# A change to a kernel

A Trainium2 kernel in raw Bass. Each change is traced through the code before it is run; then its result is given, and at the end why.

## The inputs

From the reference program:

~~~python
kernel_name = 'mk_decoder_preln_d2_seqx_r4_13de55'
~~~

The reference program's inputs, by name, type and shape:

~~~text
x: float32 [2, 512, 256]
ctx_1024: float32 [2, 1024, 256]
L0_attn_Wq: float32 [256, 256]
L0_attn_bq: float32 [256]
L0_attn_Wk: float32 [256, 256]
L0_attn_bk: float32 [256]
L0_attn_Wv: float32 [256, 256]
L0_attn_bv: float32 [256]
L0_attn_Wo: float32 [256, 256]
L0_attn_bo: float32 [256]
L0_xattn_Wq: float32 [256, 256]
L0_xattn_bq: float32 [256]
L0_xattn_Wk: float32 [256, 256]
L0_xattn_bk: float32 [256]
L0_xattn_Wv: float32 [256, 256]
L0_xattn_bv: float32 [256]
L0_xattn_Wo: float32 [256, 256]
L0_xattn_bo: float32 [256]
L0_ffn_gate_w: float32 [256, 8]
L0_ffn_w_gate: float32 [8, 256, 512]
L0_ffn_w_up: float32 [8, 256, 512]
L0_ffn_w_down: float32 [8, 512, 256]
L0_ffn_ws_gate: float32 [256, 512]
L0_ffn_ws_up: float32 [256, 512]
L0_ffn_ws_down: float32 [512, 256]
L1_attn_Wqkv: float32 [256, 768]
L1_attn_Wout: float32 [256, 256]
L1_xattn_Wq: float32 [256, 512]
L1_xattn_Wk: float32 [256, 512]
L1_xattn_Wv: float32 [256, 512]
L1_xattn_Wo: float32 [512, 256]
L1_xattn_bo: float32 [256]
L1_ffn_W1: float32 [8, 256, 1024]
L1_ffn_b1: float32 [8, 1024]
L1_ffn_W2: float32 [8, 1024, 256]
L1_ffn_b2: float32 [8, 256]
~~~

## The kernel

This version passes the check below. Parts that the changes do not touch are left out, as marked.

~~~python
import numpy as np
from contextlib import ExitStack, contextmanager
import concourse.bass as bass
from concourse import mybir
FP32 = mybir.dt.float32
BF16 = mybir.dt.bfloat16
FP32R = mybir.dt.float32r
I32 = mybir.dt.int32
U32 = mybir.dt.uint32
ALU = mybir.AluOpType
ACT = mybir.ActivationFunctionType
AX = mybir.AxisListType
P = 128
B, S, E = 2, 512, 256
# ... lines 15 to 18 left out
CT = CTX // P
KE = E // P
H, D = 16, 16
G = H // 4
# ... lines 23 to 26 left out
ROWS = D * len(Q_ROWS)
MAX_ROWS = 2
# ... lines 29 to 33 left out
class Scope:
# ... lines 35 to 40 left out
    def sem(self, name):
        s = self.ctx.enter_context(self.nc.semaphore(f"{self.tag}_{name}"))
        self.sems.append(s)
        return s
@contextmanager
def stage(nc, tag):
    with ExitStack() as ctx:
        s = Scope(nc, ctx, tag)
        yield s
        for sem in s.sems:
            nc.gpsimd.sem_clear(sem)
# ... lines 52 to 63 left out
def chain_of(engine, sem):
    n = [0]
    def link(ins):
        n[0] += 1
        ins.then_inc(sem, 1)
        engine.wait_ge(sem, n[0])
    return link
def stage_setup(nc, A, R):
    with stage(nc, "setup") as s:
        ctx_tok = s.sb("ctx_tok", [P, B * CT, E])
        tp = [s.ps(f"tp{i}") for i in range(4)]
        x_in, ctx_in, w_in = s.sem("x_in"), [s.sem(f"ctx_in{b}") for b in range(B)], s.sem("w_in")
        ident_step, ident_ready = s.sem("ident_step"), s.sem("ident_ready")
        transposed, evacuated = s.sem("transposed"), s.sem("evacuated")
        made, high_done = s.sem("made"), s.sem("high_done")
        with nc.Block() as block:
            @block.sync
            def _(sp):
                sp.dma_start(R.x[:, :, :], A["x"].rearrange("b (t p) e -> p (b t) e", p=P)).then_inc(x_in, 16)
                for b in range(B):
                    sp.dma_start(ctx_tok[:, b * CT:(b + 1) * CT, :],
                                 A["ctx_1024"][b].rearrange("(t p) e -> p t e", p=P)).then_inc(ctx_in[b], 16)
                sp.dma_start(R.rope[:, :, :, :], A["rope"].rearrange("c (t p) d -> p c t d", p=P)).then_inc(w_in, 16)
                sp.wait_ge(w_in, 16)
                sp.wait_ge(x_in, 16)
            @block.gpsimd
            def _(pool):
# ... lines 91 to 93 left out
                nc.gpsimd.memset(R.window[:, :, :], 0.0).then_inc(ident_step, 1)
# ... lines 95 to 98 left out
                nc.gpsimd.affine_select(out=R.window[:, 0, 0:P], in_=R.window[:, 0, 0:P], compare_op=ALU.is_ge,
                                        fill=NEG, base=0, pattern=[[1, P]], channel_multiplier=-1).then_inc(made, 1)
                nc.gpsimd.affine_select(out=R.window[:, 0, P:2 * P], in_=R.window[:, 0, P:2 * P],
                                        compare_op=ALU.is_gt, fill=NEG, base=0, pattern=[[-1, P]],
                                        channel_multiplier=1).then_inc(made, 1)
                nc.gpsimd.affine_select(out=R.window[:, 1, 0:P], in_=R.window[:, 1, 0:P], compare_op=ALU.is_gt,
                                        fill=NEG, base=0, pattern=[[1, P]], channel_multiplier=-1).then_inc(made, 1)
                nc.gpsimd.affine_select(out=R.window[:, 1, P:2 * P], in_=R.window[:, 1, P:2 * P],
# ... lines 107 to 112 left out
            def _(pe):
                pe.wait_ge(ident_ready, 1)
                for n, (b, k, q) in enumerate(banks):
# ... lines 116 to 123 left out
            def _(dve):
                for n, (b, k, q) in enumerate(banks):
                    dve.wait_ge(high_done, n + 1)
                    part = R.ctxT[:, k, b * CTX + q * 512:b * CTX + (q + 1) * 512]
                    nc.vector.tensor_tensor(part.lo, tp[n % 4][:, :], part.hi.bitcast(FP32), ALU.subtract)\
                        .then_inc(evacuated, 1)
            @block.scalar
            def _(act):
                nc.scalar.preload_act_table_set(TABLE_SET)
                for n, (b, k, q) in enumerate(banks):
# ... lines 134 to 136 left out
def stage_norm(nc, R, tag, loads=(), padded=None, splits=()):
    with stage(nc, tag) as s:
# ... lines 139 to 142 left out
        step, var_ready, rs_step, rs_ready = s.sem("step"), s.sem("var"), s.sem("rs_step"), s.sem("rs")
        normed, transposed, high_done, evac = s.sem("normed"), s.sem("transposed"), s.sem("high_done"), s.sem("evac")
        w_high, w_low = s.sem("w_high"), s.sem("w_low")
        weights_in, zeroed = s.sem("weights_in"), s.sem("zeroed")
        banks = [(k, q) for q in range(NT // 4) for k in range(KE)]
        with nc.Block() as block:
            @block.gpsimd
            def _(pool):
                if padded is not None:
                    nc.gpsimd.memset(padded[:, :, :], 0.0).then_inc(zeroed, 1)
            @block.sync
            def _(sp):
                if padded is not None:
                    sp.wait_ge(zeroed, 1)
                for dst, src in loads:
                    sp.dma_start(dst, src, allow_slow_non_contiguous=True).then_inc(weights_in, 16)
                if loads:
                    sp.wait_ge(weights_in, 16 * len(loads))
            @block.vector
            def _(dve):
# ... lines 163 to 172 left out
                link(nc.vector.tensor_tensor(a[:, :], r[:, :], r[:, :], ALU.mult))
                link(nc.vector.tensor_tensor(a[:, :], a[:, :], ve[:, :], ALU.mult))
                link(nc.vector.tensor_scalar(a[:, :], a[:, :], -0.5, 1.5, ALU.mult, ALU.add))
                link(nc.vector.tensor_tensor(r[:, :], r[:, :], a[:, :], ALU.mult))
                link(nc.vector.scalar_tensor_tensor(out=nb[:, :], in0=mv[:, :, 0], scalar=-1.0, in1=r[:, :],
                                                    op0=ALU.mult, op1=ALU.mult))
                for t in range(NT):
                    nc.vector.tensor_scalar(R.xn[:, t, :], R.x[:, t, :], r[:, t:t + 1], nb[:, t:t + 1],
                                            ALU.mult, ALU.add).then_inc(normed, 1)
                for n, (k, q) in enumerate(banks):
                    dve.wait_ge(high_done, n + 1)
                    part = R.xnT[:, k, q * 512:(q + 1) * 512]
                    nc.vector.tensor_tensor(part.lo, tp[n][:, :], part.hi.bitcast(FP32), ALU.subtract).then_inc(evac, 1)
                for i, (full, part) in enumerate(splits):
                    dve.wait_ge(w_high, i + 1)
                    nc.vector.tensor_tensor(part.lo, full, part.hi.bitcast(FP32), ALU.subtract).then_inc(w_low, 1)
            @block.scalar
            def _(act):
# ... lines 191 to 195 left out
                for n, (k, q) in enumerate(banks):
# ... lines 197 to 204 left out
            def _(pe):
                for n, (k, q) in enumerate(banks):
# ... lines 207 to 211 left out
def stage_project(nc, R, tag, m, kind, wq, wk, wv, bq=None, bk=None, bv=None):
# ... lines 213 to 219 left out
    with stage(nc, f"{tag}p") as s:
# ... lines 221 to 230 left out
        tok_mm, tok_evac, tok_ready = s.sem("tok_mm"), s.sem("tok_evac"), s.sem("tok_ready")
        aux_used, ss_ready, norm_step, norm_ready = (s.sem(n) for n in ("aux_used", "ss_ready", "norm_step", "norm_ready"))
        v_mm, v_evac = s.sem("v_mm"), s.sem("v_evac")
        feat_ready, high_ready, rest_ready, rest_used = (s.sem(n) for n in ("feat", "high", "rest", "rest_used"))
        dve_step, middle_ready, stored, ones, reduced = (s.sem(n) for n in (
# ... lines 236 to 239 left out
        with nc.Block() as block:
            @block.tensor
            def _(pe):
# ... lines 243 to 262 left out
                for n, (b, which, mt, c) in enumerate(chunks):
# ... lines 264 to 281 left out
            def _(act):
                nc.scalar.preload_act_table_set(TABLE_SET)
                if kind == "yat":
# ... lines 285 to 288 left out
                for n, chunk in enumerate(chunks):
                    bias = {"q": bq, "k": bk}[chunk[1]] if cross else None
                    act.wait_ge(feat_ready, n + 1)
                    if bias is None:
                        nc.scalar.activation(part_of(chunk, 0), feat[n % 4][:, :], ACT.Copy).then_inc(high_ready, 1)
                    else:
                        nc.scalar.activation(part_of(chunk, 0), feat[n % 4][:, :], ACT.Identity,
                                             bias=bias[:, chunk[2]:chunk[2] + 1]).then_inc(high_ready, 1)
            @block.vector
            def _(dve):
                link = chain_of(dve, dve_step)
                heads = lambda ap: ap.rearrange("p (h d) -> p h d", d=D)
                def value(n):
# ... lines 302 to 304 left out
                    for i in range(2):
                        if bv is not None:
# ... lines 307 to 310 left out
                if kind == "yat":
# ... lines 312 to 327 left out
                    for n in range(n_tok):
                        nc.vector.tensor_tensor(heads(qk[:, n, :]), heads(qk[:, n, :]),
                                                lns[:, n, :].unsqueeze(2).broadcast_to([P, H, D]), ALU.mult)\
                            .then_inc(tok_ready, 1)
                if kind == "rope":
                    half = D // 2
                    for n in range(n_tok):
# ... lines 335 to 340 left out
                        nc.vector.tensor_tensor(a, ps, table(0, 0, D), ALU.mult)
                        nc.vector.tensor_tensor(r[:, :, 0:half], ps[:, :, half:D], table(1, 0, half), ALU.mult)
                        nc.vector.tensor_tensor(r[:, :, half:D], ps[:, :, 0:half], table(1, half, D), ALU.mult)\
# ... lines 344 to 346 left out
                for n, chunk in enumerate(chunks):
                    bias = {"q": bq, "k": bk}[chunk[1]] if cross else None
# ... lines 349 to 351 left out
                    nc.vector.scalar_tensor_tensor(
                        out=rest[:, n % 2, :], in0=feat[n % 4][:, :],
                        scalar=0.0 if bias is None else bias[:, chunk[2]:chunk[2] + 1],
                        in1=part_of(chunk, 0), op0=ALU.add, op1=ALU.subtract).then_inc(rest_ready, 1)
# ... lines 356 to 361 left out
            def _(pool):
                for n in range(n_tok):
                    pool.wait_ge(tok_evac, n + 1)
                    if kind == "yat":
                        if n >= 4:
                            pool.wait_ge(reduced, n - 3)
                        nc.gpsimd.tensor_tensor(aux[:, n % 4, :], qk[:, n, :], qk[:, n, :], ALU.mult).then_inc(aux_used, 1)
                    else:
                        nc.gpsimd.tensor_tensor(qk[:, n, :], qk[:, n, :], aux[:, n % 4, :], ALU.add).then_inc(tok_ready, 1)
                for n, chunk in enumerate(chunks):
                    pool.wait_ge(middle_ready, n + 1)
                    nc.gpsimd.tensor_tensor(part_of(chunk, 2), rest[:, n % 2, :], part_of(chunk, 1), ALU.subtract)\
                        .then_inc(rest_used, 1)
            @block.sync
            def _(sp):
                done = n_dma = 0
                for b in range(B):
                    for comp, scratch, n in ((qc, m.q_dram[b], KE), (kc, m.k_dram[b], KE * keys // 512)):
                        done += n
                        sp.wait_ge(rest_used, done)
                        for part in range(PARTS):
                            sp.dma_start(scratch[part].rearrange("(k p) t -> p k t", p=P), comp[:, part, b, :, :])\
                                .then_inc(stored, 16)
                            n_dma += 1
                sp.wait_ge(stored, 16 * n_dma)
def stage_attend(nc, R, tag, m, kind):
    yat, window = kind == "yat", kind == "rope"
    kt_n = CT if kind == "cross" else ST
    keys = kt_n * P
    GR = B * G
    QPG = 1 if window else kt_n // 2
    UPG = 4 * QPG
    units = GR * UPG
    cols = 7 * P if window else 1024
    rows = ROWS if yat else ROWS + MAX_ROWS
    PR = 8
    NS, NA = (3, 2) if yat else (2, 1)
    AHEAD = 2 if window else 1
    MU = 8 if window else 32
    LAG = 6 if yat else 4
    base = [2 * P * t for t in range(ST)]
    width = [2 * P] * (ST - 1) + [P]
    loads_per_group = len(Q_ROWS) + len(K_ROWS)
    with stage(nc, f"{tag}a") as s:
        qst = s.sb("qst", [ROWS + MAX_ROWS, H, S], BF16)
        kst = s.sb("kst", [ROWS + MAX_ROWS, H, keys], BF16)
        probs = s.sb("probs", [P, PR, 1024])
        lnb = s.sb("lnb", [P, 3, 1024]) if yat else None
        den, rec, accs = (s.sb(n, [P, 2, 512]) for n in ("den", "rec", "accs"))
        sc = [s.ps(f"sc{i}", [P, 1024]) for i in range(NS)]
        acc = [s.ps(f"acc{i}") for i in range(NA)]
        if not yat:
            side_ps = [s.ps(f"side{i}") for i in range(3)]
            mx = s.sb("mx", [P, 2, ST, 4, 2])
            mxm = s.sb("mxm", [P, 2, ST, 4])
# ... lines 417 to 428 stand in the diff
        def side_tasks(u):
# ... lines 430 to 443 stand in the diff
                def load(gr):
                    b, g = divmod(gr, G)
                    if b:
                        sp.wait_ge(scores_ready, UPG * (gr - G + 1))
                    for rows_of, dram, stack in ((Q_ROWS, m.q_dram, qst), (K_ROWS, m.k_dram, kst)):
                        for i, part in enumerate(rows_of):
                            sp.dma_start(stack[D * i:D * (i + 1), 4 * g:4 * g + 4, :],
                                         dram[b][part, 4 * D * g:4 * D * (g + 1), :].rearrange("(h d) t -> d h t", d=D))\
# ... lines 452 to 458 stand in the diff
                        sp.dma_start(qst[ROWS + i:ROWS + i + 1, 4 * g:4 * g + 4, :], neg[:, i, :])\
                            .then_inc(placed[gr % 2], 16)
                for gr in range(G):
                    load(gr)
                if not yat:
                    for gr in range(AHEAD):
                        place(gr)
                for gr in range(GR):
                    if not yat and not window and gr + AHEAD < GR:
                        place(gr + AHEAD)
                    if gr + G < GR:
                        load(gr + G)
                    if window and gr + AHEAD < GR:
                        place(gr + AHEAD)
            @block.gpsimd
            def _(pool):
                nc.gpsimd.memset(m.vaug[:, :, :, D:VW], 1.0).then_inc(ones, 1)
# ... lines 476 to 481 stand in the diff
                    pe.wait_ge(stack_in[gr % G], 16 * loads_per_group * (gr // G + 1))
                def side(n):
                    kind, gr, i = order[n]
                    ps = side_ps[n % 3]
                    if n >= 3:
                        pe.wait_ge(side_done, n - 2)
                    if kind == "rows":
                        pe.wait_ge(max_done, gr + 1)
                        for t in range(ST):
                            last = nc.tensor.transpose(ps[0:4, t * P:(t + 1) * P], mxm[:, gr % 2, t, :], R.ident[:, :])
                        last.then_inc(side_mm, 1)
                        return
                    if i == 0:
                        stacks(gr)
                    if window:
                        h, half = 4 * (gr % G) + i // 2, i % 2
                        for t in (2 * half, 2 * half + 1):
                            lo = 0 if t else P
                            out = ps[:, 2 * P * (t % 2) + lo:2 * P * (t % 2 + 1)]
                            nc.tensor.matmul(out, R.ident_b[:, :], R.window[:, 1, lo:], start=True, stop=False)
                            last = nc.tensor.matmul(out, qst[0:ROWS, h, t * P:(t + 1) * P],
                                                    kst[0:ROWS, h, (t - 1) * P + lo:(t + 1) * P],
                                                    start=False, stop=True)
                    else:
                        h, qt, half = 4 * (gr % G) + i // 8, i // 2 % 4, i % 2
                        last = nc.tensor.matmul(ps[:, :], qst[0:ROWS, h, qt * P:(qt + 1) * P],
                                                kst[0:ROWS, h, half * 512:(half + 1) * 512], start=True, stop=True)
                    last.then_inc(side_mm, 1)
                def scores(u, half):
                    gr, kp = u // UPG, u % UPG // 4
                    h, ps = 4 * (gr % G) + u % 4, sc[u % NS]
                    if u % UPG == 0 and half == 0:
                        stacks(gr)
                        if not yat:
# ... lines 516 to 522 stand in the diff
                            nc.tensor.matmul(out, R.ident_b[:, :], R.window[:, 0, 0:width[t]], start=True, stop=False)
                            last = nc.tensor.matmul(out, kst[0:rows, h, t * P:(t + 1) * P],
                                                    qst[0:rows, h, t * P:t * P + width[t]], start=False, stop=True)
                    else:
                        kt = 2 * kp + half
                        last = nc.tensor.matmul(ps[:, half * 512:(half + 1) * 512], kst[0:rows, h, kt * P:(kt + 1) * P],
                                                qst[0:rows, h, :], start=True, stop=True)
                    if half == 1:
                        last.then_inc(scores_ready, 1)
                def pv(quad, piece):
# ... lines 533 to 539 stand in the diff
                    out, last = acc[gr % NA], None
                    if window:
                        for kt in ([piece] if piece == 0 else [piece - 1, piece]):
                            at = base[kt] + (P if kt < piece else 0)
                            for j in range(4):
                                last = nc.tensor.matmul(
                                    out[VW * j:VW * (j + 1), piece * P:(piece + 1) * P],
                                    m.vaug[:, b * kt_n + kt, 4 * g + j, :], probs[:, (4 * quad + j) % PR, at:at + P],
                                    start=kt == max(piece - 1, 0), stop=kt == piece)
                    else:
                        i, kt = piece // 2, 2 * kp + piece // 2
                        for j in (2 * (piece % 2), 2 * (piece % 2) + 1):
                            last = nc.tensor.matmul(
                                out[VW * j:VW * (j + 1), :], m.vaug[:, b * kt_n + kt, 4 * g + j, :],
                                probs[:, (4 * quad + j) % PR, i * 512:(i + 1) * 512],
                                start=kt == 0, stop=kt == kt_n - 1)
                    if piece == 3:
                        last.then_inc(pv_done, 1)
                for n in range(len(before)):
                    side(n)
                n = len(before)
                for u in range(units + LAG):
                    due = len(side_tasks(u))
                    for piece in range(3):
                        if piece < 2 and u < units:
                            scores(u, piece)
                        if piece == 2 and u >= LAG:
                            pv((u - LAG) // 4, (u - LAG) % 4)
                        for _ in range((due + 2 - piece) // 3):
                            side(n)
                            n += 1
            @block.scalar
            def _(act):
                nc.scalar.preload_act_table_set(TABLE_SET)
                def weights(u):
                    act.wait_ge(scores_ready, u + 1)
                    if u >= PR:
                        act.wait_ge(pv_done, (u - PR) // 4 + 1)
                    nc.scalar.activation(probs[:, u % PR, 0:cols], sc[u % NS][:, 0:cols], ACT.Exp,
                                         scale=float(D) ** -0.5).then_inc(probs_ready, 1)
# ... lines 580 to 590 stand in the diff
                    act.wait_ge(den_ln, gr + 1)
                    nc.scalar.activation(rec[:, gr % 2, :], rec[:, gr % 2, :], ACT.Exp, scale=-1.0).then_inc(den_rec, 1)
                for u in range(units):
                    if yat:
# ... lines 595 to 602 stand in the diff
                link = chain_of(dve, step)
                def side(n):
                    kind, gr, i = order[n]
                    ps, out = side_ps[n % 3], mx[:, gr % 2]
                    dve.wait_ge(side_mm, n + 1)
                    if kind == "rows":
                        if gr >= 1:
                            dve.wait_ge(placed[(gr - 1) % 2], 16 * MAX_ROWS * ((gr - 1) // 2 + 1))
                        high, mid = (neg[:, i, :] for i in range(MAX_ROWS))
# ... lines 612 to 620 stand in the diff
                        if half == 0:
                            nc.vector.tensor_reduce(out=out[:, 0, j, 0:1], in_=ps[:, P:2 * P], op=ALU.max, axis=AX.X)
                            ins = nc.vector.tensor_reduce(out=out[:, 1, j, 0:1], in_=ps[:, 2 * P:4 * P], op=ALU.max,
                                                          axis=AX.X)
                        else:
                            ins = nc.vector.tensor_reduce(out=out[:, 2:4, j, 0],
                                                          in_=ps[:, :].rearrange("p (t k) -> p t k", t=2),
                                                          op=ALU.max, axis=AX.X)
                    else:
                        ins = nc.vector.tensor_reduce(out=out[:, i // 2 % 4, i // 8, i % 2:i % 2 + 1], in_=ps[:, :],
                                                      op=ALU.max, axis=AX.X)
                    ins.then_inc(side_done, 1)
                    if i == MU - 1:
                        dve.wait_ge(side_done, n + 1)
                        if window:
                            nc.vector.tensor_copy(mxm[:, gr % 2], mx[:, gr % 2, :, :, 0]).then_inc(max_done, 1)
                        else:
# ... lines 638 to 647 stand in the diff
                                                   in1=lnb[:, u % 3, :], op0=ALU.add, op1=ALU.mult).then_inc(probs_ready, 1)
                def sums_before(gr):
                    a, d = accs[:, gr % 2, :], den[:, gr % 2, :]
                    dve.wait_ge(pv_done, (gr + 1) * QPG)
                    nc.vector.tensor_copy(a, acc[gr % NA][:, :]).then_inc(acc_free, 1)
                    dve.wait_ge(acc_free, gr + 1)
                    if yat:
                        link(nc.vector.stream_shuffle(d, a, [D + i % D for i in range(VW)]))
                        nc.vector.tensor_scalar_add(d, d, 1e-6).then_inc(den_ready, 1)
                    else:
                        nc.vector.stream_shuffle(d, a, [D + i % D for i in range(VW)]).then_inc(den_ready, 1)
                def sums_after(gr):
                    a, d, r = accs[:, gr % 2, :], den[:, gr % 2, :], rec[:, gr % 2, :]
                    dve.wait_ge(den_rec, gr + 1)
                    link(nc.vector.tensor_tensor(d, d, r, ALU.mult))
                    link(nc.vector.scalar_tensor_tensor(out=d, in0=d, scalar=-2.0, in1=r, op0=ALU.add, op1=ALU.mult))
                    nc.vector.scalar_tensor_tensor(out=m.outT[gr // G][:, gr % G, :], in0=a, scalar=-1.0, in1=d,
                                                   op0=ALU.mult, op1=ALU.mult)
                for n in range(len(before)):
                    side(n)
                n = len(before)
                sums_due = None
# ... lines 670 to 681 stand in the diff
                        n += 1
                    if sums_due is not None:
                        sums_after(sums_due)
                        sums_due = None
                sums_before(GR - 1)
                sums_after(GR - 1)
def stage_out(nc, R, tag, outT, w, bias):
    with stage(nc, f"{tag}o") as s:
        ps = [s.ps(f"y{i}") for i in range(NT)]
        ready, added = s.sem("ready"), s.sem("added")
        with nc.Block() as block:
            @block.tensor
            def _(pe):
                for t in range(NT):
                    b, at = t // ST, t % ST * P
                    for g in range(G):
                        last = nc.tensor.matmul(ps[t][:, 0:E], outT[b][:, g, at:at + P], w[:, g, :],
                                                start=g == 0, stop=bias is None and g == G - 1)
                    if bias is not None:
                        last = nc.tensor.matmul(ps[t][:, 0:E], R.ones_row[:, :], bias[:, :], start=False, stop=True)
                    last.then_inc(ready, 1)
            @block.vector
            def _(dve):
                for t in range(NT):
                    dve.wait_ge(ready, t + 1)
                    nc.vector.tensor_tensor(R.x[:, t, :], R.x[:, t, :], ps[t][:, 0:E], ALU.add).then_inc(added, 1)
def attention16(nc, A, R, tag, kind, wq, wk, wv, wo, bq=None, bk=None, bv=None, bo=None):
    keys = CTX if kind == "cross" else S
    with ExitStack() as ctx:
        m = Resident()
        def sb(name, shape, dt=FP32, ctx=ctx):
            return ctx.enter_context(nc.sbuf_tensor(f"{tag}_{name}", shape, dt))
        m.vaug = sb("vaug", [P, B * keys // P, H, VW])
        m.outT = [R.xn[:, :, :].rearrange("p (g a) e -> p g (a e)", g=G), sb("out1", [P, G, S])[:, :, :]]
        m.q_dram, m.k_dram = ([nc.dram_tensor(f"{tag}_{n}_parts{b}", (PARTS, E, t), BF16, kind="Internal").ap()
                               for b in range(B)] for n, t in (("q", S), ("k", keys)))
        w_out = sb("wo", [P, G, E])
        wo_j = wo.rearrange("(g j d) n -> j d g n", g=G, j=4)
        loads = [(w_out[VW * j:VW * j + D, :, :], wo_j[j]) for j in range(4)]
        b_out = None
        if bo is not None:
            b_out = sb("bo", [1, E])
            loads.append((b_out[:, :], bo.rearrange("(a n) -> a n", a=1)))
        with ExitStack() as projection:
            w = [Pair(*(sb(n + part, [P, KE, E], FP32R, projection) for part in "hl")) for n in ("wq", "wk", "wv")]
            bias = []
            for n, a in (("bq", bq), ("bk", bk)):
                t = None
                if a is not None:
                    t = sb(n, [P, KE] if kind == "cross" else [P, E], FP32, projection)
                    loads.append((t[:, :], a.rearrange("(m p) -> p m", p=P) if kind == "cross" else a.partition_broadcast(P)))
                bias.append(t)
            if bv is not None:
                bias.append(sb("bv", [P, E], FP32, projection))
                loads.append((bias[2][:, :], bv.partition_broadcast(P)))
# ... lines 737 to 741 left out
            stage_project(nc, R, tag, m, kind, *w, *bias)
        stage_attend(nc, R, tag, m, kind)
        stage_out(nc, R, tag, m.outT, w_out, b_out)
def stage_wide(nc, R, wq, wk, wv, w_out, b_out):
    HP = H1 // 2
    PAIRS = B * HP
    units = PAIRS * CT
    RP, PR, LAG = 3, 3, 2
    CQ = CTX // 512
    def side_tasks(p, i):
# ... lines 752 to 754 left out
        if p + 1 < PAIRS:
            out += [("max", p + 1, k) for k in range(16 * i // 5, 16 * (i + 1) // 5) if i < 5]
            if i == 6:
                out.append(("rows", p + 1, 0))
        if p // 2 + 1 < PAIRS // 2:
            out += [("v", p // 2 + 1, 2 * (p % 2) + k) for k, at in enumerate((5, 7)) if i == at]
# ... lines 761 to 765 left out
    before = [("q", 0, 0), ("k", 0, 0), ("k", 0, 1)] + [("max", 0, i) for i in range(8)]
    before += [("q", 1, 0), ("k", 1, 0), ("k", 1, 1)] + [("max", 0, i) for i in range(8, 16)]
    before += [("v", 0, i) for i in range(2)] + [("rows", 0, 0)] + [("v", 0, i) for i in range(2, 4)]
    behind = [("den", PAIRS - 1, 0)] + [("out", 1, i) for i in range(ST)]
    order = before + [t for p in range(PAIRS) for i in range(CT) for t in side_tasks(p, i)] + behind
    number = {t: n for n, t in enumerate(order)}
    with stage(nc, "c") as s:
# ... lines 773 to 775 left out
        probs = s.sb("probs", [P, PR, 1024])
# ... lines 777 to 782 left out
        sc = [s.ps(f"sc{i}", [P, 1024]) for i in range(2)]
        side_ps = [s.ps(f"side{i}") for i in range(2)]
        acc, sums = s.ps("acc"), s.ps("sums")
        side_mm, side_done, high_done = s.sem("side_mm"), s.sem("side_done"), s.sem("high_done")
        twin_done = s.sem("twin_done")
        scores_ready, probs_ready, pv_done, summed = (s.sem(n) for n in ("scores_ready", "probs_ready", "pv_done", "summed"))
        acc_copied, den_ln, den_rec, divided = (s.sem(n) for n in ("acc_copied", "den_ln", "den_rec", "divided"))
        pads, max_done, step = s.sem("pads"), s.sem("max_done"), s.sem("step")
# ... lines 791 to 794 left out
        with nc.Block() as block:
            @block.gpsimd
            def _(pool):
# ... lines 798 to 805 left out
                for u in range(units):
# ... lines 807 to 809 left out
                    pool.wait_ge(probs_ready, u + 1)
# ... lines 811 to 815 left out
                    nc.gpsimd.tensor_tensor(out, probs[:, (u - 1) % PR, :] if kt == 1 else out, probs[:, u % PR, :],
                                            ALU.add).then_inc(summed, 1)
            @block.tensor
            def _(pe):
                def side(n):
                    kind, p, i = order[n]
                    ps = side_ps[n % 2]
                    if n >= 2:
                        pe.wait_ge(side_done, n - 1)
# ... lines 825 to 836 left out
                    if kind == "max":
                        slot, qt, c = p % RP * 2 + i // 8, i // 2 % 4, i % 2
                        pe.wait_ge(side_done, number["k", p, 1] + 1)
# ... lines 840 to 842 left out
                    if kind == "rows":
                        pe.wait_ge(max_done, p + 1)
# ... lines 845 to 861 left out
                    last.then_inc(side_mm, 1)
                def scores(u, j):
                    p, kt = u // CT, u % CT
                    if kt == 0 and j == 0:
                        pe.wait_ge(side_done, number["rows", p, 0] + 1)
                        pe.wait_ge(pads, 1 + 4 * RP)
                    if u >= 2 and j == 0:
                        pe.wait_ge(probs_ready, u - 1)
                    slot, out = p % RP * 2 + j, sc[u % 2][:, j * 512:(j + 1) * 512]
# ... lines 871 to 874 left out
                def pv(u):
                    p, kt = u // CT, u % CT
                    pe.wait_ge(probs_ready, u + 1)
                    if kt == 0:
                        if p >= 1:
                            pe.wait_ge(acc_copied, p)
                        pe.wait_ge(side_done, number["v", p // 2, 3] + 1)
                    for j in range(2):
                        at = (2 * (p % 2) + j) * D1
                        last = nc.tensor.matmul(acc[D1 * j:D1 * (j + 1), :], v[:, p // 2 % 2, kt, at:at + D1],
                                                probs[:, u % PR, j * 512:(j + 1) * 512], start=kt == 0, stop=kt == CT - 1)
                    last.then_inc(pv_done, 1)
# ... lines 887 to 890 left out
                for u in range(units + LAG):
                    due = len(side_tasks(u // CT, u % CT)) if u < units else 0
                    for piece in range(3):
                        if piece < 2 and u < units:
# ... lines 895 to 900 left out
                for n in range(n, len(order)):
                    side(n)
            @block.scalar
            def _(act):
                nc.scalar.preload_act_table_set(TABLE_SET)
                copies = [0]
                def side(n):
                    kind, p, i = order[n]
                    if kind == "den":
                        act.wait_ge(side_done, n + 1)
# ... lines 911 to 913 left out
                    if kind in "qk":
                        act.wait_ge(side_mm, n + 1)
# ... lines 916 to 933 left out
                for u in range(units):
                    act.wait_ge(scores_ready, u + 1)
                    if u >= PR:
                        act.wait_ge(pv_done, u - PR + 1)
                        act.wait_ge(summed, sums_with(u - PR))
                    nc.scalar.activation(probs[:, u % PR, :], sc[u % 2][:, :], ACT.Exp, scale=float(D1) ** -0.5)\
                        .then_inc(probs_ready, 1)
# ... lines 941 to 943 left out
                for n in range(n, len(order)):
                    side(n)
            @block.vector
            def _(dve):
                link = chain_of(dve, step)
                highs = [0]
                def side(n):
                    kind, p, i = order[n]
                    ps = side_ps[n % 2]
                    dve.wait_ge(side_mm, n + 1)
                    if kind in "qk":
                        highs[0] += 1
                        dve.wait_ge(high_done, highs[0])
                        for j in range(2):
# ... lines 958 to 963 left out
                            last = nc.vector.tensor_tensor(low, ps[own, :], high.bitcast(FP32), ALU.subtract)
                    if kind == "v":
                        if p >= 2:
                            dve.wait_ge(pv_done, 2 * CT * (p - 1))
# ... lines 968 to 972 left out
                    if kind == "rows":
                        dve.wait_ge(pads, 1 + 4 * RP)
                        for j in range(2):
                            row = D1 * (1 - j)
                            last = nc.vector.tensor_scalar(q2[row:row + 1, p % RP * 2 + j, :], ps[row:row + 1, :], -1.0,
                                                           None, ALU.mult)
# ... lines 979 to 983 left out
                    last.then_inc(side_done, 1)
                    if kind == "max" and i == 15:
                        dve.wait_ge(side_done, n + 1)
                        nc.vector.tensor_tensor(mxm[:, p % 2], mx[:, p % 2, :, :, 0], mx[:, p % 2, :, :, 1], ALU.max)\
                            .then_inc(max_done, 1)
                def copy_acc(p):
                    dve.wait_ge(pv_done, CT * (p + 1))
# ... lines 991 to 993 left out
                def divide(p):
# ... lines 995 to 997 left out
                    link(nc.vector.tensor_tensor(d, d, r, ALU.mult))
                    link(nc.vector.scalar_tensor_tensor(out=d, in0=d, scalar=-2.0, in1=r, op0=ALU.add, op1=ALU.mult))
                    nc.vector.scalar_tensor_tensor(out=outT[:, p % HP, :], in0=acc_s[:, :], scalar=-1.0, in1=d,
                                                   op0=ALU.mult, op1=ALU.mult).then_inc(divided, 1)
# ... lines 1002 to 1004 left out
                for u in range(units):
# ... lines 1006 to 1016 left out
                for n in range(n + 1, len(order)):
# ... lines 1018 to 1031 left out
def route_top2(nc, R, s, m, gate_w, block):
# ... lines 1033 to 1038 left out
    ready, shifted, exps, iota_done, step = (s.sem(n) for n in ("r_logits", "r_shifted", "r_exps", "r_iota", "r_step"))
    bc = lambda ap: ap.broadcast_to([P, NT, NE])
    @block.tensor
    def _(pe):
# ... lines 1043 to 1046 left out
        last.then_inc(ready, 1)
# ... lines 1048 to 1055 left out
    def _(dve):
        link = chain_of(dve, step)
        v = nc.vector
        dve.wait_ge(ready, 1)
        link(v.tensor_reduce(out=col[:, :, 0], in_=logits[:, :, :], op=ALU.max, axis=AX.X))
        v.tensor_tensor(e[:, :, :], logits[:, :, :], bc(col[:, :, :]), ALU.subtract).then_inc(shifted, 1)
# ... lines 1062 to 1064 left out
        link(v.tensor_tensor(e[:, :, :], e[:, :, :], bc(col[:, :, :]), ALU.mult))
# ... lines 1066 to 1075 left out
        link(v.tensor_tensor(top[:, :, :], top[:, :, :], bc(col[:, :, :]), ALU.mult))
# ... lines 1077 to 1081 left out
        link(v.tensor_tensor(m.we[:, :, :], m.we[:, :, :], bc(top[:, :, 0:1]), ALU.mult))
        link(v.tensor_tensor(we2[:, :, :], we2[:, :, :], bc(top[:, :, 1:2]), ALU.mult))
        link(v.tensor_tensor(m.we[:, :, :], m.we[:, :, :], we2[:, :, :], ALU.add))
def route_hash(nc, R, s, m, block):
# ... lines 1086 to 1089 left out
    iota_done, step = s.sem("h_iota"), s.sem("h_step")
    b1_t, b1_ready, wt_mm, wt_done = (s.sem(n) for n in ("h_b1t", "h_b1", "h_wt_mm", "h_wt"))
    tp = s.ps("b1_tp")
    wps = s.ps("wt_ps", [NE, N])
    routed = s.sem("h_routed")
# ... lines 1095 to 1098 left out
    def _(pe):
        rows = m.b1_rows.shape[0]
        nc.tensor.transpose(tp[:, 0:rows], m.b1_rows[:, :], R.ident[0:rows, 0:rows]).then_inc(b1_t, 1)
# ... lines 1102 to 1106 left out
    def _(dve):
# ... lines 1108 to 1116 left out
        link(v.tensor_tensor(c[:, :, :], a[:, :, :], c[:, :, :], ALU.mult))
        link(v.tensor_tensor(a[:, :, :], r[:, :, :], sm[:, :, :], ALU.is_lt))
        link(v.tensor_tensor(r[:, :, :], r[:, :, :], c[:, :, :], ALU.subtract))
        link(v.tensor_scalar(c[:, :, :], sm[:, :, :], 0.0, None, ALU.is_lt))
        link(v.tensor_tensor(c[:, :, :], a[:, :, :], c[:, :, :], ALU.mult))
# ... lines 1122 to 1126 left out
        for i, out in enumerate((m.we, we2)):
# ... lines 1128 to 1133 left out
        v.tensor_scalar(m.we[:, :, :], m.we[:, :, :], 0.5, None, ALU.mult).then_inc(routed, 1)
# ... lines 1135 to 1137 left out
def stage_experts(nc, R, m, tag, experts, hid, gated):
    HT = hid // P
    n_w = 3 if gated else 2
    slot_w = n_w * KE * hid
    CH = N // 512
    units = [(e, c) for e in range(len(experts)) for c in range(CH)]
    with stage(nc, tag) as s:
# ... lines 1145 to 1152 left out
        w_in, w_high, w_low, hid_done, h_high = (s.sem(n) for n in ("w_in", "w_high", "w_low", "hid_done", "h_high"))
        first_ready, act_done, h_done, y_ready, y_added = (s.sem(n) for n in (
# ... lines 1155 to 1160 left out
        with nc.Block() as block:
            @block.sync
            def _(sp):
                for e, (*drams, _) in enumerate(experts):
                    if e >= 1:
                        sp.wait_ge(w_low, e)
                    at = 0
                    for src in drams:
                        n = src.shape[0] * src.shape[1] // P
                        sp.dma_start(wfull[:, at:at + n].rearrange("p (k n) -> p k n", n=src.shape[1]),
# ... lines 1171 to 1173 left out
            def _(pe):
                def first(n):
                    e, c = units[n]
# ... lines 1177 to 1189 left out
                def second(n):
                    e, c = units[n]
# ... lines 1192 to 1201 left out
                for n in range(len(units) + 1):
                    if n < len(units):
# ... lines 1204 to 1206 left out
                if not gated:
                    for t in range(NT):
                        u = 4 * len(units) + t
# ... lines 1210 to 1213 left out
            def _(act):
# ... lines 1215 to 1228 left out
                for n, (e, c) in enumerate(units):
                    for i in range(HT):
# ... lines 1231 to 1236 left out
                        else:
                            if u >= 3:
                                act.wait_ge(h_done, u - 2)
                            nc.scalar.activation(hid_t[:, u % 3, :], up[u % 3][:, :], ACT.Relu,
                                                 bias=m.b1[:, e * HT + i:e * HT + i + 1]).then_inc(hid_done, 1)
# ... lines 1242 to 1245 left out
                high_part(len(units) * HT - 1)
            @block.vector
            def _(dve):
                def low_weights(e):
                    dve.wait_ge(w_high, e + 1)
                    nc.vector.tensor_tensor(wslot.lo[:, e % 2, :], wfull[:, :], wslot.hi[:, e % 2, :].bitcast(FP32),
                                            ALU.subtract).then_inc(w_low, 1)
                def low_part(u):
                    n, i = u // HT, u % HT
                    dve.wait_ge(h_high, u + 1)
                    nc.vector.tensor_tensor(hT.lo[:, n % 2, i, :], hid_t[:, u % 3, :],
                                            hT.hi[:, n % 2, i, :].bitcast(FP32), ALU.subtract).then_inc(h_done, 1)
                def residual(n):
                    e, c = units[n]
                    column = experts[e][-1]
                    for t in range(4):
# ... lines 1262 to 1264 left out
                        if column is None:
                            nc.vector.tensor_tensor(x, down[u % 2][:, 0:E], x, ALU.add).then_inc(y_added, 1)
                        else:
                            nc.vector.scalar_tensor_tensor(out=x, in0=down[u % 2][:, 0:E],
                                                           scalar=m.we[:, 4 * c + t, column:column + 1], in1=x,
                                                           op0=ALU.mult, op1=ALU.add).then_inc(y_added, 1)
                low_weights(0)
                for n in range(len(units) + 1):
                    if n < len(units):
                        for i in range(HT):
                            u = n * HT + i
                            if gated:
# ... lines 1277 to 1279 left out
                                nc.vector.tensor_tensor(hid_t[:, u % 3, :], act_t[:, u % 3, :], up[u % 3][:, :], ALU.mult)\
# ... lines 1281 to 1283 left out
                            e, c = units[n]
# ... lines 1285 to 1291 left out
                if not gated:
                    for t in range(NT):
                        u = 4 * len(units) + t
# ... lines 1295 to 1327 left out
def build(nc, A, out, upto=None):
    with ExitStack() as ctx:
# ... lines 1330 to 1337 left out
        R.window = sb("window", [P, 2, 2 * P], BF16)
# ... lines 1339 to 1344 left out
        parts = [
            lambda: attention16(nc, A, R, "ya", "yat", *a("L0_attn", ("Wq", "Wk", "Wv", "Wo", "bq", "bk", "bv", "bo"))),
# ... lines 1347 to 1353 left out
        with ExitStack() as ctx_tiles:
            R.ctxT = Pair(*(ctx_tiles.enter_context(nc.sbuf_tensor(f"ctxT_{n}", [P, KE, B * CTX], FP32R)) for n in "hl"))
            stage_setup(nc, A, R)
            for i, part in enumerate(parts):
                if upto is None or i in upto:
                    part()
        if upto is None or len(parts) in upto:
            experts_hash(nc, A, R)
        with stage(nc, "store") as s:
            with nc.Block() as block:
                @block.sync
                def _(sp):
                    sp.dma_start(out.rearrange("b (t p) e -> p (b t) e", p=P), R.x[:, :, :]).then_inc(stored, 16)
                    sp.wait_ge(stored, 16)
# ... lines 1368 to 1391 left out
~~~

## The check

Each version is built for the chip and then run in the instruction-level simulator with its race detector on. The run must end, and the outputs must be finite and agree with the reference within bounds. A version can fail by a data race, a semaphore race, a deadlock, NaN or inf, wrong values, a read of memory that it has not written, or a refusal by the build. The simulator fills memory that was never written with NaN and refuses most reads of bytes that still belong to an earlier tile.

## Change 1, to the kernel above

~~~diff
--- before.py
+++ after.py
@@ -417,12 +417,16 @@
             neg = s.sb("neg", [4, MAX_ROWS, S], BF16)
         stack_in = [s.sem(f"stack_in{g}") for g in range(G)]
         scores_ready, probs_ready, pv_done = s.sem("scores_ready"), s.sem("probs_ready"), s.sem("pv_done")
+        squared, pool_probs = s.sem("squared"), s.sem("pool_probs")
         ln_done, rec_done, once_done, ones = s.sem("ln_done"), s.sem("rec_done"), s.sem("once_done"), s.sem("ones")
         den_ready, den_ln, den_rec, step, acc_free, acc_in = (s.sem(n) for n in (
             "den_ready", "den_ln", "den_rec", "step", "acc_free", "acc_in"))
-        side_mm, side_done, max_done, neg_step, neg_ready = (s.sem(n) for n in (
-            "side_mm", "side_done", "max_done", "neg_step", "neg_ready"))
+        side_mm, side_done, max_done, neg_step = (s.sem(n) for n in ("side_mm", "side_done", "max_done", "neg_step"))
         placed = [s.sem(f"placed{i}") for i in range(2)]
+        def on_pool(u):
+            return yat and u % 4 == 3
+        def ready(n):
+            return (n - n // 4, n // 4) if yat else (n, 0)
         def after(u):
             g = u // UPG - 1
             return g if g >= 0 and u % UPG == min(6 if yat else 4, UPG - 1) else None
@@ -430,14 +434,15 @@
             g, i = u // UPG + AHEAD, u % UPG
             if yat or u >= units:
                 return []
-            over = 4 if window else 11
+            over = 4 if window else 12
             mus = range(MU * min(i, over) // over, MU * min(i + 1, over) // over) if g < GR else []
             rows_g = g - 1 if window else g
-            rows_due = AHEAD <= rows_g < GR and i == (1 if window else 11)
+            rows_due = AHEAD <= rows_g < GR and i == (1 if window else 12)
             return [("max", g, k) for k in mus] + ([("rows", rows_g, 0)] if rows_due else [])
         before = [] if yat else [("max", g, k) for g in range(AHEAD) for k in range(MU)] + [
             ("rows", g, 0) for g in range(AHEAD)]
         order = before + [task for u in range(units) for task in side_tasks(u)]
+        number = {task: n for n, task in enumerate(order)}
         with nc.Block() as block:
             @block.sync
             def _(sp):
@@ -452,7 +457,7 @@
                                 .then_inc(stack_in[g], 16)
                 def place(gr):
                     g = gr % G
-                    sp.wait_ge(neg_ready, gr + 1)
+                    sp.wait_ge(side_done, number["rows", gr, 0] + 1)
                     if gr >= G:
                         sp.wait_ge(scores_ready, UPG * (gr - G + 1))
                     for i in range(MAX_ROWS):
@@ -476,6 +481,12 @@
                 if not yat:
                     pool.wait_ge(ones, 1)
                     nc.gpsimd.memset(kst[ROWS:ROWS + MAX_ROWS, :, :], 1.0).then_inc(ones, 1)
+                for u in range(units):
+                    if on_pool(u):
+                        pool.wait_ge(squared, ready(u + 1)[1])
+                        pool.wait_ge(rec_done, u + 1)
+                        nc.gpsimd.tensor_tensor(probs[:, u % PR, :], probs[:, u % PR, :], lnb[:, u % 3, :], ALU.mult)\
+                            .then_inc(pool_probs, 1)
             @block.tensor
             def _(pe):
                 def stacks(gr):
@@ -516,7 +527,10 @@
                             pe.wait_ge(placed[gr % 2], 16 * MAX_ROWS * (gr // 2 + 1))
                             pe.wait_ge(ones, 2)
                     if u >= NS and half == 0:
-                        pe.wait_ge(probs_ready, u - NS + 1)
+                        if on_pool(u - NS):
+                            pe.wait_ge(squared, ready(u - NS + 1)[1])
+                        else:
+                            pe.wait_ge(probs_ready, ready(u - NS + 1)[0])
                     if window:
                         for t in (2 * half, 2 * half + 1):
                             out = ps[:, base[t]:base[t] + width[t]]
@@ -533,7 +547,9 @@
                     gr, kp = quad // QPG, quad % QPG
                     b, g = divmod(gr, G)
                     if piece == 0:
-                        pe.wait_ge(probs_ready, 4 * quad + 4)
+                        pe.wait_ge(probs_ready, ready(4 * quad + 4)[0])
+                        if yat:
+                            pe.wait_ge(pool_probs, ready(4 * quad + 4)[1])
                         pe.wait_ge(ones, 1)
                         if kp == 0 and gr >= NA:
                             pe.wait_ge(acc_free, gr - NA + 1)
@@ -580,11 +596,19 @@
                 def reciprocals(u):
                     act.wait_ge(scores_ready, u + 1)
                     if u >= 3:
-                        act.wait_ge(probs_ready, u - 2)
+                        if on_pool(u - 3):
+                            act.wait_ge(pool_probs, ready(u - 2)[1])
+                        else:
+                            act.wait_ge(probs_ready, ready(u - 2)[0])
                     nc.scalar.activation(lnb[:, u % 3, :], sc[u % NS][:, :], ACT.Ln, bias=R.yat_one[:, 0:1], scale=-1.0)\
                         .then_inc(ln_done, 1)
                     act.wait_ge(ln_done, u + 1)
                     nc.scalar.activation(lnb[:, u % 3, :], lnb[:, u % 3, :], ACT.Exp, scale=-1.0).then_inc(rec_done, 1)
+                    if on_pool(u):
+                        if u >= PR:
+                            act.wait_ge(pv_done, (u - PR) // 4 + 1)
+                        nc.scalar.activation(probs[:, u % PR, :], sc[u % NS][:, :], ACT.Square, bias=1.0)\
+                            .then_inc(squared, 1)
                 def sums(gr):
                     act.wait_ge(den_ready, gr + 1)
                     nc.scalar.activation(rec[:, gr % 2, :], den[:, gr % 2, :], ACT.Ln).then_inc(den_ln, 1)
@@ -595,8 +619,9 @@
                         reciprocals(u)
                     else:
                         weights(u)
-                    if after(u) is not None:
-                        sums(after(u))
+                    g = after(u - 1) if yat and u else None if yat else after(u)
+                    if g is not None:
+                        sums(g)
                 sums(GR - 1)
             @block.vector
             def _(dve):
@@ -612,9 +637,7 @@
                         nc.vector.tensor_scalar(high, ps[0:4, :], -1.0, None, ALU.mult).then_inc(neg_step, 1)
                         dve.wait_ge(neg_step, gr + 1)
                         nc.vector.scalar_tensor_tensor(out=mid, in0=ps[0:4, :], scalar=-1.0, in1=high, op0=ALU.mult,
-                                                       op1=ALU.subtract).then_inc(neg_ready, 1)
-                        dve.wait_ge(neg_ready, gr + 1)
-                        nc.vector.nop().then_inc(side_done, 1)
+                                                       op1=ALU.subtract).then_inc(side_done, 1)
                         return
                     if window:
                         j, half = i // 2, i % 2
@@ -638,10 +661,12 @@
                             nc.vector.tensor_tensor(mxm[:, gr % 2], mx[:, gr % 2, :, :, 0], mx[:, gr % 2, :, :, 1],
                                                     ALU.max).then_inc(max_done, 1)
                 def weights(u):
+                    if on_pool(u):
+                        return
                     dve.wait_ge(rec_done, u + 1)
                     nc.vector.scalar_tensor_tensor(out=lnb[:, u % 3, :], in0=sc[u % NS][:, :], scalar=1.0,
                                                    in1=lnb[:, u % 3, :], op0=ALU.add, op1=ALU.mult).then_inc(once_done, 1)
-                    dve.wait_ge(once_done, u + 1)
+                    dve.wait_ge(once_done, ready(u + 1)[0])
                     if u >= PR:
                         dve.wait_ge(pv_done, (u - PR) // 4 + 1)
                     nc.vector.scalar_tensor_tensor(out=probs[:, u % PR, :], in0=sc[u % NS][:, :], scalar=1.0,
@@ -670,12 +695,11 @@
                 for u in range(units):
                     if after(u) is not None:
                         sums_before(after(u))
-                        if yat:
-                            sums_after(after(u))
-                        else:
-                            sums_due = after(u)
+                        sums_due = after(u)
                     if yat:
                         weights(u)
+                        if u >= 2 and after(u - 2) is not None:
+                            sums_after(after(u - 2))
                         continue
                     for _ in side_tasks(u):
                         side(n)
~~~

### Trace

1. Hunks in order.
- Semaphores: `squared` and `pool_probs` added, `neg_ready` removed. `on_pool(u)` and `ready(n)` are new.
- `side_tasks`: 11 becomes 12; `number` is added.
- `place`: now waits on `side_done`.
- Pool: loop multiplying `probs` by `lnb`.
- PE: `scores` and `pv` waits split between `squared`, `probs_ready` and `pool_probs`.
- ACT: `reciprocals` gains a `Square` into `probs`; its slot wait is split; `sums` moves one unit later for yat.
- DVE: "rows" increments `side_done` directly; `weights` skips pool units; `once_done` is recounted; `sums_after` for yat moves two units later.

2. Constants for yat: kt_n is 4 (S=512, P=128), so QPG=2, UPG=8, G=4, GR=8, units=64. NS=3, PR=8, LAG=6. `on_pool` holds for u=3, 7, …, 63. `ready(4)` is (3,1), `ready(64)` is (48,16).

3. Can a score bank be overwritten early? scores(6) reuses sc[0] of unit 3 and waits `squared` >= `ready(4)[1]` = 1. `Square` follows unit 3's `Ln` on ACT, and `act.wait_ge(ln_done, u + 1)` stands between, so both reads of the bank are over. scores(7) waits `probs_ready` >= `ready(5)[0]` = 4, which is units 0, 1, 2, 4. At the last trip, scores(63) waits for unit 60: `ready(61)` = (46,15), and non-pool units up to 60 number 46. The counts match.

4. Can DVE and ACT meet in one PSUM bank? `weights` returns on pool units, so DVE never reads sc of unit 3. On unit 4 it waits `rec_done` >= 5, after ACT's `Ln` of that bank. Each `sc` tile covers two whole banks, so neighbouring units use different banks.

5. `lnb` slots: reciprocals(6) writes lnb[0], last read by Pool for unit 3, and waits `pool_probs` >= 1. reciprocals(7) waits `probs_ready` >= 4 for unit 4. The Pool read of lnb for unit u follows `pool.wait_ge(rec_done, u + 1)`. `once_done` reaches `ready(u+1)[0]` exactly at unit u, for example 4 at u=4, so the in-place chain on DVE stays ordered.

6. `probs` slots: `Square` for u=11 writes slot 3 after `pv_done` >= (11-8)//4+1 = 1, so quad 0 has been read. Pool then multiplies after `squared` >= 3. pv(quad 0) waits `probs_ready` >= 3 and `pool_probs` >= 1. Core k reads and writes its own partitions only, and Pool touches SBUF alone, so the operands are legal. The Trainium skill's ScalarE page allows an immediate bias and lists square as a cheap function; `TABLE_SET` itself is left out. (sc+1)² times the reciprocal equals the two DVE products it replaces.

7. Do the moved sums deadlock? At u=14 DVE runs sums_before(0), needing `pv_done` 2. Quad 1 piece 3 is issued by PE at u=13, after scores(13), which waits on unit 10; DVE has passed that. ACT does reciprocals(15), then sums(0), since `after(14)` is 0; reciprocals(15) needs unit 12 (done) and `pv_done` 2 (done). DVE runs weights(16), needing `rec_done` 17. ACT reaches that after sums(0), whose `den_ready` DVE already raised at u=14. Then sums_after(0) needs `den_rec` 1. No cycle appears.

8. For non-yat, `sp.wait_ge(side_done, number["rows", gr, 0] + 1)` replaces `neg_ready`. DVE increments `side_done` once per task in FIFO order; the "rows" increment rides on the write of `mid`, and `high` is completed by the `neg_step` wait. For cross, UPG=16: all 32 maxima fit in i=0..11, and rows come at i=12 < 16. The order holds. The window keeps over=4, and `ready` gives (n,0), leaving its `probs_ready` waits as before.

9. Does every group receive its division? `after(u)` is non-None at u=14, 22, 30, 38, 46, 54, 62, for groups 0 to 6. sums_before runs at each. sums_after runs under `if u >= 2 and after(u - 2) is not None`, hence at u=16, 24, 32, 40, 48, 56 and, for group 6, u=64. The loop is `range(units)` and ends at 63.

10. Is group 6 picked up elsewhere? `sums_due = after(u)` is set to 6 at u=62, but for yat the `continue` skips `if sums_due is not None: sums_after(sums_due)`. That block is inside the loop. After the loop stand only `sums_before(GR - 1)` and `sums_after(GR - 1)`, group 7. The removed `if yat: sums_after(after(u))` formerly covered group 6. ACT is not short: at u=63 it runs sums(6), so `den_rec` still reaches 8 and nothing hangs.

11. What are the bytes? Group 6 gives `m.outT[6 // 4][:, 6 % 4, :]` = outT[1][:, 2, :], part of the fresh tile `sb("out1", [P, G, S])`. The shown writer of that slice is sums_after(6). stage_out, for t=4..7 (b=1), runs `outT[b][:, g, at:at + P]` with g=2 and reads it.

12. Could older finite data lie there? "ya" is the first part. Before it, setup's `ctx_tok` took 16·256·4 = 16384 bytes per partition. `vaug` takes 8·16·32·4 = 16384, with `out1` after it. On a stack allocation `out1` lies just beyond `ctx_tok`, in bytes with no shown writer. Zero weight rows would not help, since NaN times zero is NaN.

13. Weighing: the slot rotation, semaphores and PSUM banks close. The lost sums_after(6) is certain on every schedule. It is forecast to be met in stage_out of the first attention as a read of the never-written slice of `out1`.

Verdict before the run: it reads memory that it has not written, or goes out of bounds (chance of passing: 3 in 100).

### Result

The version read memory that it had not written, or went out of bounds.

~~~text
RuntimeError: Attempt to read data for sbuf tensor ya_out1 (id: 20) accessed memory that's uninitialized
~~~

## Trying a fix

Steps 9 to 11 found this. The message's `ya_out1` is `m.outT[1]` of the yat attention, whose slice `[:, 2, :]` only `sums_after(6)` writes. The repair must supply that call once, after the loop, where the two-unit delay carries it.

~~~diff
--- before.py
+++ after.py
@@ -708,4 +708,6 @@
                         sums_after(sums_due)
                         sums_due = None
+                if yat:
+                    sums_after(GR - 2)
                 sums_before(GR - 1)
                 sums_after(GR - 1)
~~~

`sums_after(6)` now waits for `den_rec` 7, which ACT raises in `sums(6)` after `reciprocals(63)`; nothing there waits on group 7's sums, so no cycle appears. Group 6 uses half 0 of `den`, `rec` and `accs`, group 7 half 1. Cross and window already finish group 6 inside the loop. The remaining risk is a fault hidden behind the early stop, in the later cross and window stages with the new `side_done` wait; their counts close on paper. Chance of passing: 90 in 100.

The patched version passed the check.

The pass confirms in the simulator that the missing `sums_after(6)` was the only fault the check met; the patched version was not run on a chip. The patch cures the fault and keeps the change whole. It adds one order: `sums_before(GR - 1)` now stands behind the `den_rec` wait for group 6. Placing the call between `sums_before(GR - 1)` and `sums_after(GR - 1)` would avoid that, but was not run.

## Why change 1 failed

A delayed call must still run once for every group before its output is read. This rule comes from the code and the message. Before the change, `if yat: sums_after(after(u))` ran on the same trip as `sums_before`, so no group whose `sums_before` ran in the loop could have its `sums_after` fall past the end of the loop. By the code a chip would be harmed too (not run): stage_out would multiply stale bytes where one batch-1 head group's attention output belongs.

The trace in hindsight. Step 9 decided it, with steps 10 and 11 tracing the missing group to `out1`. Step 6 is false in one place: it has the Trainium skill's ScalarE page list square as a cheap function. The page's cheap functions that appear in every set are "relu, copy, identity, abs"; square stands among the functions and in the 1 ULP row. Whether the left-out `TABLE_SET` holds it was open, and the patched version's pass shows only that the outputs were right in the simulator. The other recounted numbers hold: 46 non-pool units up to 60, (48,16), and 16384 bytes for both tiles. The 32 for `VW` in step 12 rests on a left-out line. The pass also supports, in the simulator, the semaphore, slot and deadlock checks of steps 3 to 8.

To carry over. When a per-group step is delayed by some loop trips, run the last groups by hand and check that each deferred call still falls inside the loop or is drained after it. Check also that a `continue` does not skip the code that consumes a pending marker.
